# A change to a kernel

A Trainium2 kernel in raw Bass. Each change is traced through the code before it is run; then its result is given, and at the end why.

## The inputs

The reference program's inputs, by name, type and shape:

~~~text
L0_attn_a_x: float32 [4, 512, 256]
L0_attn_a_log_decay: float32 [16]
L0_attn_a_Wq: float32 [256, 256]
L0_attn_a_Wk: float32 [256, 256]
L0_attn_a_Wv: float32 [256, 256]
L0_attn_a_Wo: float32 [256, 256]
L0_attn_a_Wg1: float32 [256, 16]
L0_attn_a_Wg2: float32 [16, 256]
L0_attn_a_norm_w: float32 [256]
L0_attn_b_Wq: float32 [256, 256]
L0_attn_b_Wk: float32 [256, 64]
L0_attn_b_Wv: float32 [256, 64]
L0_attn_b_Wout: float32 [256, 256]
L0_ffn_gate_weight: float32 [32, 256]
L0_ffn_gate_up_proj: float32 [32, 192, 256]
L0_ffn_down_proj: float32 [32, 256, 96]
~~~

## The kernel

This version passes the check below. Parts that the changes do not touch are left out, as marked.

~~~python
from contextlib import ExitStack, contextmanager
import concourse.bass as bass
import numpy as np
from concourse import mybir
F32 = mybir.dt.float32
F32R = mybir.dt.float32r
I32 = mybir.dt.int32
U32 = mybir.dt.uint32
ALU = mybir.AluOpType
ACT = mybir.ActivationFunctionType
AX = mybir.AxisListType
P = 128
B, N, D = 4, 512, 256
TT = N // P
NT = B * TT
KD = D // P
H, HD = 16, 16
KV = 4
G = H // KV
PAD = 32
E, TOPK, KEEP = 32, 8, 0.8
RANKS = TOPK - 1
assert (TOPK - 1) / TOPK > KEEP
INTER = 96
QKV = D + 2 * KV * HD
ROW = D + 2 * E
# ... lines 27 to 34 stand in the diff
LATER = 11
RESULTS_AT = PARTS_AT - RESULTS * 2 * D * 4
TILES = NT * RANKS + E
COVERED[-1] = TILES
PHASES = ((1, 24), (2, 28), (3, TILES - 52))
WIDE = E * 2 * INTER
AREA = 4 * TT * H * HD + TT * QKV + 3 * 4 * TT * KV * HD
PASSES = (("hi", "hi"), ("hi", "lo"), ("lo", "hi"))
@contextmanager
def signals(nc):
    given = []
    def sem(name):
        given.append(nc.alloc_semaphore(name))
        return given[-1]
    yield sem
    nc.clear_and_free_semaphores(given)
    nc.all_engine_barrier()
class Area:
    def __init__(self, nc, ctx, name, columns):
        ctx.enter_context(nc.sbuf_tensor(name, [P, columns], F32))
        self.nc, self.name, self.end = nc, name, nc.sbuf_base
        self.start = self.end - 4 * columns
class Placer:
    def __init__(self, area, use, at=None):
        self.area, self.use, self.at = area, use, area.start if at is None else at
    def take(self, name, shape, dt):
        size = int(np.prod(shape[1:])) * 4
        v = self.area.nc.alloc_sbuf_tensor_at(f"{self.use}_{name}", shape, dt, offset=self.at)
# ... lines 63 to 65 left out
def loaded_parts(nc, ctx, name, shape):
    hi = ctx.enter_context(nc.sbuf_tensor(f"{name}_hi", shape, F32R))
# ... lines 68 to 70 left out
    def __init__(self, eng, sem, base=0):
        self.eng, self.sem, self.base, self.n = eng, sem, base, 0
# ... lines 73 to 82 left out
def product(nc, out, stationary, moving, start, stop):
    pairs = [(s, m, sp, mp) for s, m in zip(stationary, moving) for sp, mp in PASSES]
    for i, (s, m, sp, mp) in enumerate(pairs):
        last = nc.tensor.matmul(out, s.hi if sp == "hi" else s.lo, m.hi if mp == "hi" else m.lo,
                                start=start and i == 0, stop=stop and i == len(pairs) - 1,
                                skip_group_check=True)
    return last
def lightning(nc, block, signal, X, ident, ps, d, area, routing, xs_dram, tables_loaded, first_loads, x_loaded, load_down):
# ... lines 91 to 104 left out
    with ExitStack() as ctx:
        def sb(n, shape, dt=F32):
            return ctx.enter_context(nc.sbuf_tensor(f"a_{n}", shape, dt))
        def sem(n):
            return signal(f"a_{n}")
        def parts(n, shape):
# ... lines 111 to 127 left out
        left = sb("left", [P, 1])
# ... lines 129 to 136 left out
        xt = parts("xt", [P, KD, W])
# ... lines 138 to 233 left out
        def split_loaded(eng, loads, loaded):
            eng.wait_ge(loaded, 16 * len(loads))
            for w, raw, _ in loads:
                nc.scalar.copy(w.hi[:, :, :], raw[:, :, :]).then_inc(w_hi_done, 1)
        def split_rest(eng, loads, before):
            for i, (w, raw, _) in enumerate(loads):
                eng.wait_ge(w_hi_done, before + i + 1)
                nc.vector.tensor_tensor(w.lo[:, :, :], raw[:, :, :], w.hi[:, :, :].bitcast(F32),
                                        ALU.subtract).then_inc(w_lo_done, 1)
        @block.sync
        def _(sp):
# ... lines 245 to 253 left out
            sp.wait_ge(kv_sb, NT)
# ... lines 255 to 492 left out
        def _(pool):
            def mask(u, b):
# ... lines 495 to 502 left out
                rows = head_rows[:, (q % 2) * 4:(q % 2) * 4 + 4][:, :, None].broadcast_to([P, 4, P])
                nc.gpsimd.tensor_tensor(q_mask[:, q % 2, :, :], src, rows, ALU.mult).then_inc(mask_ready, 1)
# ... lines 505 to 539 left out
        def _(dve):
# ... lines 541 to 544 left out
            def project(s, g, h, b):
                if s == 0:
                    norm.scale(dve, g, x_half(g, h, b))
                if s == 1:
                    dve.wait_ge(norm.hi_ready, KD * (g + 1))
                    nc.vector.tensor_tensor(xt.lo[:, :, :], front_of(s, g).rearrange("p (k n) -> p k n", k=KD),
                                            xt.hi[:, :, :].bitcast(F32), ALU.subtract).then_inc(norm.lo_ready, KD)
# ... lines 552 to 590 left out
            def finish(n, q, b):
                c = TT * b + n
                if q == 0 and exists(c - 3):
                    dve.wait_ge(og_hi, c - 2)
                    nc.vector.tensor_tensor(og_t.lo[:, :, :], ps[:, bank_y, 0:D].rearrange("p (k n) -> p k n", k=KD),
                                            og_t.hi[:, :, :].bitcast(F32), ALU.subtract).then_inc(og_lo, 1)
                if q == 2 and exists(c - 3):
                    dve.wait_ge(y_ready, c - 2)
                    x = X[:, bass.ds(c - 3, 1), :]
                    nc.vector.tensor_tensor(x, x, ps[:, bank_y, D:2 * D][:, None, :], ALU.add).then_inc(y_added, 1)
# ... lines 601 to 609 left out
                if q == 2 and exists(c - 2):
                    rows = og[:, n % 2, :].rearrange("p (h e) -> p h e", e=HD)
# ... lines 612 to 618 left out
                if q == 3 and exists(c - 1):
                    dve.wait_ge(sq_ready, c)
                    nc.vector.tensor_reduce(ss[:, :], sq[:, :].rearrange("p (h e) -> p h e", e=HD),
                                            AX.X, ALU.add).then_inc(ss_ready, 1)
# ... lines 623 to 625 left out
                    nc.vector.tensor_scalar(ms[:, :], ss[:, :], 1.0 / HD, 1e-5, ALU.mult, ALU.add).then_inc(ms_ready, 1)
# ... lines 627 to 673 left out
        return y_added, NT
class Norm:
    def __init__(self, nc, take, signal, name, xn, tiles=TT):
        def sb(n, shape):
            return take(f"{name}_{n}", shape, F32)
        def sem(n):
            return signal(f"{name}_{n}")
        self.nc, self.xn, self.tiles = nc, xn, tiles
        self.steps = 2 * tiles + 1
# ... lines 683 to 695 left out
    def statistics(self, eng, steps, f, x):
# ... lines 697 to 704 left out
        nc.vector.tensor_tensor(self.var_eps[:, :], self.mean_var[:, :, 1], self.eps[:, :],
                                ALU.add).then_inc(self.var_ready, 1)
# ... lines 707 to 710 left out
    def scale(self, eng, f, x):
# ... lines 712 to 714 left out
        for t in range(self.tiles):
            self.nc.vector.tensor_scalar(self.xn[:, t, :], x[:, t, :], self.mean_var[:, t, 0:1],
                                         self.rstd[:, t:t + 1], ALU.subtract, ALU.mult).then_inc(self.xn_ready, 1)
# ... lines 718 to 726 left out
    def low(self, eng, f, k, xt, bank):
        eng.wait_ge(self.hi_ready, KD * f + k + 1)
        self.nc.vector.tensor_tensor(xt.lo[:, k, :], bank[:, 0:self.tiles * P], xt.hi[:, k, :].bitcast(F32),
                                     ALU.subtract).then_inc(self.lo_ready, 1)
    def wait_low(self, eng, f, k):
        eng.wait_ge(self.lo_ready, KD * f + k + 1)
class Tables:
    def __init__(self, nc, sb):
        self.upper = sb("upper", [P, P])
        self.ones = sb("ones", [P, P])
        self.w_r = sb("w_r", [P, KD, E])
        self.pad_rows = sb("pad_rows", [P, ROW])
# ... lines 739 to 742 left out
        self.expert = sb("expert", [P, CLASSES * E])
        self.first_row = sb("first_row", [P, E])
        self.carry = sb("carry", [P, E])
        self.slot = sb("slot", [P, TT])
class Routing:
# ... lines 748 to 751 left out
    RINGS = 2
    ALL = TT * RANKS
    def __init__(self, nc, take, signal, name, X, ident, tables, rows, xt, tab, pads, index):
        def sb(n, shape, dt=F32):
            return take(f"{name}_{n}", shape, dt)
        def sem(n):
            return signal(f"{name}_{n}")
        self.nc, self.X, self.ident, self.tables = nc, X, ident, tables
        self.rows, self.xt, self.tab, self.pads, self.index = rows, xt, tab, pads, index
# ... lines 761 to 777 left out
        self.ones8 = sb("ones8", [P, CLASSES * E])
        self.cum = sb("cum", [P, TT, TOPK])
        self.active = sb("active", [P, TT, RANKS])
        self.kept = sb("kept", [P, TT, RANKS])
        self.inactive = sb("inactive", [P, TT, RANKS])
        self.key = sb("key", [P, TT, TOPK])
        self.mass = sb("mass", [P, TT])
        self.mass_c = sb("mass_c", [P, TT])
        self.rmass = sb("rmass", [P, TT])
        self.rest = sb("rest", [P, TT, E + TOPK])
        self.found = sb("found", [P, TT, E])
        self.chosen = sb("chosen", [P, TT, E])
# ... lines 790 to 797 stand in the diff
        self.begin = sb("begin", [P, CLASSES, E])
        self.bound = sb("bound", [P, CLASSES, E])
        self.avail = sb("avail", [P, CLASSES, E])
        self.upto = sb("upto", [P, CLASSES, E])
        self.since = sb("since", [P, CLASSES, E])
        self.done_tiles = sb("done_tiles", [P, E])
        self.le = sb("le", [P, 2, CLASSES, E])
        self.own = sb("own", [P, 2, CLASSES, E])
        self.nth = self.own[:, 0, 0:TT, :]
        self.ahead = sb("ahead", [P, CLASSES, E])
# ... lines 808 to 823 left out
    def set_constants(self):
        nc = self.nc
        nc.vector.memset(self.prob[:, :, E:], -1.0).then_inc(self.const_set, 1)
        nc.vector.memset(self.key[:, :, RANKS:], -1.0).then_inc(self.const_set, 1)
# ... lines 828 to 833 left out
    def x_rows(self, f):
        return self.rows[:, f % self.RINGS, :, :]
# ... lines 836 to 840 left out
    def scatter(self, pool, f, k, xs):
        t, r = k // RANKS, k % RANKS
# ... lines 843 to 847 left out
    def tensor(self, pe, step, f, banks, apart=False):
        nc, ps = self.nc, banks
# ... lines 850 to 861 left out
        if step == 6:
            pe.wait_ge(self.xt_ready, KD * (f + 1))
            for k in range(KD):
                for t in range(TT):
                    ins = nc.tensor.matmul(ps[2][t * E:(t + 1) * E, 0:P], self.tables.w_r[:, k, :],
# ... lines 867 to 870 left out
            pe.wait_ge(self.rows_sb, f + 1)
            nc.tensor.transpose(ps[2][:, P:2 * P], self.logit_rows[:, :], self.ident[:, :]).then_inc(self.logit_ready, 1)
        if step == 11:
            pe.wait_ge(self.chosen_ready, f + 1)
            out = ps[3][:, 0:TT * E]
            nc.tensor.matmul(out, self.tables.upper[:, :], self.chosen[:, :, :], start=True, stop=False)
            nc.tensor.matmul(out, self.tables.ones[:, :], self.before[:, 0:TT, :], start=False, stop=True)
# ... lines 878 to 883 stand in the diff
        if step in (4, 5):
            k = step - 4
            act.wait_ge(self.turned, KD * f + k + 1)
            nc.scalar.copy(self.xt[:, k, :], banks[k]).then_inc(self.xt_ready, 1)
        if step == 6:
            act.wait_ge(self.rows_ready, f + 1)
            nc.scalar.copy(self.logit_rows[:, :], banks[2][:, 0:P]).then_inc(self.rows_sb, 1)
# ... lines 891 to 893 left out
    def vector(self, dve, step, f, banks):
        nc, tables = self.nc, self.tables
        steps = Steps(dve, self.vec)
        steps.n = self.vec_n
        def each(v, n):
            return v[:, :, None].broadcast_to([P, TT, n])
        if step == 0:
            for t in range(TT):
                steps(nc.vector.bn_stats(self.stats[:, t, :], self.X[:, f * TT + t, :]))
# ... lines 903 to 906 left out
            nc.vector.tensor_scalar(self.var_eps[:, :], self.mean_var[:, :, 1], 1e-5, None,
                                    ALU.add).then_inc(self.var_ready, 1)
        if step == 2:
            dve.wait_ge(self.rstd_ready, f + 1)
            if f >= self.RINGS:
                dve.wait_ge(self.scattered[f - self.RINGS], 16 * self.ALL)
            rows = self.x_rows(f)
            for t in range(TT):
                nc.vector.tensor_scalar(rows[:, t, 0:D], self.X[:, f * TT + t, :], self.mean_var[:, t, 0:1],
                                        self.rstd[:, t:t + 1], ALU.subtract, ALU.mult).then_inc(self.xn_ready, 1)
        if step == self.TURN_LOGITS:
            dve.wait_ge(self.logit_ready, f + 1)
            logit = banks[2][:, P:P + TT * E].rearrange("p (t e) -> p t e", e=E)
            steps(nc.vector.tensor_reduce(self.top[:, :], logit, AX.X, ALU.max))
            steps.settle()
            nc.vector.tensor_tensor(self.shift[:, :, :], logit, each(self.top, E),
                                    ALU.subtract).then_inc(self.shifted, 1)
        if step == 7:
            dve.wait_ge(self.const_set, self.CONSTANTS)
            dve.wait_ge(self.exp_done, f + 1)
            steps(nc.vector.tensor_reduce(self.den[:, :], self.ex[:, :, :], AX.X, ALU.add))
# ... lines 928 to 935 left out
        if step == 8:
            for t in range(TT):
                steps(nc.vector.tensor_copy(self.key[:, t, 0:RANKS], self.best[:, t, 0:RANKS]))
# ... lines 939 to 943 left out
            src = tables.carry[:, :] if f == 0 else self.before[:, TT, :]
            steps(nc.vector.tensor_copy(self.before[:, 0, :], src))
# ... lines 946 to 948 left out
            for t in range(TT):
                steps(nc.vector.tensor_tensor(self.before[:, t + 1, :], self.before[:, t, :], self.chosen[:, t, :],
                                              ALU.add))
# ... lines 952 to 954 left out
            nc.vector.tensor_reduce(self.total[:, :], self.best[:, :, :], AX.X,
                                    ALU.add).then_inc(self.chosen_ready, 1)
        if step == 9:
# ... lines 958 to 965 left out
            steps(nc.vector.tensor_tensor_scan(self.nth.rearrange("p t e -> p (t e)"),
                                               self.ones8[:, 0:TT * E],
                                               self.chosen[:, :, :].rearrange("p t e -> p (t e)"), 0.0, ALU.mult,
                                               ALU.add))
            for t in range(TT):
                steps(nc.vector.tensor_tensor_scan(self.cum[:, t, :], self.ones8[:, 0:TOPK], self.renorm[:, t, :],
                                                   0.0, ALU.mult, ALU.add))
            steps.settle()
            steps(nc.vector.tensor_scalar(self.active[:, :, 1:RANKS], self.cum[:, :, 0:RANKS - 1], KEEP, None,
                                          ALU.is_lt))
            steps.settle()
        if step == 10:
            steps(nc.vector.scalar_tensor_tensor(out=self.x_rows(f)[:, :, D + E:ROW], in0=self.nth,
                                                 scalar=float(f * TT * P * RANKS), in1=each(tables.slot, E),
                                                 op0=ALU.add, op1=ALU.add))
            steps(nc.vector.tensor_tensor(self.kept[:, :, :], self.best[:, :, 0:RANKS], self.active[:, :, :], ALU.mult))
            steps(nc.vector.tensor_scalar(self.inactive[:, :, :], self.active[:, :, :], -1.0, None, ALU.add))
            steps.settle()
            steps(nc.vector.tensor_reduce(self.mass[:, :], self.kept[:, :, :], AX.X, ALU.add))
            steps(nc.vector.tensor_tensor(self.key[:, :, 0:RANKS], self.kept[:, :, :], self.inactive[:, :, :], ALU.add))
# ... lines 986 to 991 left out
            steps(nc.vector.tensor_tensor(self.found[:, :, :], self.prob[:, :, 0:E], self.rest[:, :, 0:E],
                                          ALU.subtract))
            steps.settle()
            steps(nc.vector.tensor_tensor(self.x_rows(f)[:, :, D:D + E], self.found[:, :, :], each(self.rmass, E),
                                          ALU.mult))
        if step == 12:
            dve.wait_ge(self.pos_ready, f + 1)
            steps.settle()
# ... lines 1000 to 1006 stand in the diff
                steps(nc.vector.max(self.placed8[:, t, :], self.place[:, t, :]))
            steps.settle()
            nc.vector.tensor_scalar(self.index[:, f, :, :], self.placed8[:, :, 0:RANKS], -1.0, None,
                                    ALU.add).then_inc(self.index_ready, 1)
            if f == B - 1:
                dve.wait_ge(self.counted, f + 1)
                nc.vector.tensor_scalar(self.pads[:, :], self.count[:, 0, :], -1.0, None, ALU.add).then_inc(self.padded, 1)
# ... lines 1014 to 1016 left out
        for n, (after, tiles) in enumerate(PHASES):
            if after == f and step in (14, 15, 16):
                self.list_tiles(dve, step, n, tiles)
    def tiles_of(self, steps, dst, count, more):
        nc = self.nc
        steps(nc.vector.tensor_scalar(self.counts[:, 0, :], count, float(more), None, ALU.add))
        steps.settle()
        steps(nc.vector.tensor_scalar(self.counts[:, 1, :], self.counts[:, 0, :], P.bit_length() - 1, None,
                                      ALU.arith_shift_right))
        steps.settle()
        steps(nc.vector.tensor_copy(dst, self.counts[:, 1, :]))
        steps.settle()
    def count_tiles(self, dve, f):
        nc, tables = self.nc, self.tables
        steps = Steps(dve, self.lst)
# ... lines 1032 to 1045 stand in the diff
        steps = Steps(dve, self.lst)
        steps.n = self.lst_n
        final = n == len(PHASES) - 1
        Q = (1, 2, CLASSES)[n]
        def flat(v):
            return v[:, 0:Q, :].rearrange("p q e -> p (q e)")
        def each(v, q=Q):
            return v[:, None, :].broadcast_to([P, q, E])
        if step == 14:
            if n == 0:
                steps(nc.vector.tensor_copy(self.bound[:, 0, :], self.whole[:, :]))
            if n == 1:
                steps(nc.vector.tensor_tensor(self.bound[:, 0, :], self.covered[:, 0, :], self.whole[:, :], ALU.min))
                steps(nc.vector.tensor_copy(self.bound[:, 1, :], self.whole[:, :]))
            if n == 2:
                steps(nc.vector.tensor_copy(self.bound[:, :, :], self.covered[:, :, :]))
# ... lines 1062 to 1067 left out
            steps(nc.vector.tensor_tensor(flat(self.avail), flat(self.bound), flat(self.begin), ALU.subtract))
# ... lines 1069 to 1071 left out
            steps(nc.vector.tensor_tensor_scan(flat(self.upto), self.ones8[:, 0:Q * E], flat(self.avail), 0.0, ALU.mult,
                                               ALU.add))
            steps.settle()
            steps(nc.vector.tensor_tensor(flat(self.since), flat(self.upto), flat(self.avail), ALU.subtract))
# ... lines 1076 to 1078 left out
        def twice(v):
            return flat(v)[:, None, :].broadcast_to([P, 2, Q * E])
        if step == 15:
            iota = tables.iota[:, :, None].broadcast_to([P, 2, Q * E])
            steps(nc.vector.tensor_tensor(both(self.le), twice(self.upto), iota, ALU.is_le))
            steps(nc.vector.tensor_tensor(both(self.own), twice(self.since), iota, ALU.is_le))
            steps(nc.vector.tensor_tensor(flat(self.ahead), flat(self.begin), flat(self.since), ALU.subtract))
            steps.settle()
            steps(nc.vector.tensor_tensor(both(self.own), both(self.own), both(self.le), ALU.subtract))
            steps(nc.vector.scalar_tensor_tensor(out=self.ahead[:, 0:Q, :], in0=self.ahead[:, 0:Q, :], scalar=float(P),
                                                 in1=each(tables.first), op0=ALU.mult, op1=ALU.add))
            steps.settle()
        if step == 16:
            steps(nc.vector.tensor_tensor(both(self.le), both(self.own),
                                          tables.expert[:, None, 0:Q * E].broadcast_to([P, 2, Q * E]), ALU.mult))
            steps(nc.vector.tensor_reduce(self.valid[:, :], both(self.own), AX.X, ALU.add))
            steps.settle()
            steps(nc.vector.tensor_reduce(self.eid[:, :], both(self.le), AX.X, ALU.add))
            steps(nc.vector.tensor_tensor(both(self.own), both(self.own), twice(self.ahead), ALU.mult))
            steps.settle()
            steps(nc.vector.tensor_reduce(self.row[:, :], both(self.own), AX.X, ALU.add))
            steps(nc.vector.tensor_tensor(self.valid[:, :], self.valid[:, :], tables.shift[:, :], ALU.mult))
            steps.settle()
            steps(nc.vector.tensor_tensor(self.row[:, :], self.row[:, :], self.valid[:, :], ALU.add))
            if not final:
                steps(nc.vector.tensor_scalar(flat(self.used), flat(self.since), -1.0, float(tiles), ALU.mult, ALU.add))
# ... lines 1105 to 1107 left out
                for q in range(Q):
                    steps(nc.vector.scalar_tensor_tensor(out=self.done_tiles[:, :], in0=self.used[:, q, :], scalar=0.0,
                                                         in1=self.done_tiles[:, :], op0=ALU.max, op1=ALU.add))
                    steps.settle()
            steps.settle()
            steps(nc.vector.tensor_copy(self.tab[:, n, 0:2], self.eid[:, :]))
            nc.vector.tensor_tensor(self.tab[:, n, 2:4], self.row[:, :], tables.dummy[:, :], ALU.add).then_inc(self.listed, 1)
        self.lst_n = steps.n
# ... lines 1116 to 1127 stand in the diff
    def wait_free(self, eng, u):
        if u >= RESULTS:
            eng.wait_ge(self.scattered[self.at(u)], 32 * (u // RESULTS))
    def wait_scattered(self, eng, pairs):
        for u in range(max(0, pairs - RESULTS), pairs):
            eng.wait_ge(self.scattered[self.at(u)], 32 * (u // RESULTS + 1))
    def scatter(self, pool, u):
        i = self.at(u)
        for j in range(2):
            self.nc.gpsimd.indirect_dma_start(
# ... lines 1138 to 1156 stand in the diff
def experts(nc, ident, ps, name, routing, w_gu, w_d, xs_dram, results, steps_at, scatters_at, results_at, loads_at,
            adds_at, out_rows, wait_weights, shared):
    RING = 8
    PAIRS = TILES // 2
    LAST = len(PHASES) - 1
    GU = 2 * INTER
    FLUSH = 4
    PADS_AT = 11
# ... lines 1165 to 1171 stand in the diff
            return ctx.enter_context(nc.sbuf_tensor(f"{name}_{n}", shape, dt))
        def sem(n):
            return signal(f"{name}_{n}")
        xs = sb("xs", [P, RING, 2, ROW])
        xts = sb("xts", [P, 2, 2 * KD * P])
        gate = sb("gate", [P, 2, 2, INTER])
        h = sb("h", [P, 2, 2, P])
        hts = sb("hts", [P, 2, 2 * P])
        loaded = [sem(f"loaded{i}") for i in range(RING)]
# ... lines 1181 to 1186 left out
        starts = [sum(tiles for _, tiles in PHASES[:n]) // 2 for n in range(len(PHASES))]
        assert nc.sbuf_base <= RESULTS_AT
        block = shared.body
        def wait_before(eng):
            eng.wait_ge(shared.finished, shared.count)
        def place(u):
            n = max(n for n, start in enumerate(starts) if start <= u)
            return n, u - starts[n]
        def from_list(eng, engine, u, first, most):
# ... lines 1196 to 1198 left out
            return nc.values_load_multi_w_load_instructions(
                routing.tab[at:at + 1, n, first:first + 2], engines=[engine], min_val=0, max_val=most,
                skip_runtime_bounds_check_because="the list is clipped to the experts and their rows")[1]
# ... lines 1202 to 1206 left out
        def _(sp):
            def load(u):
# ... lines 1209 to 1214 left out
                if u >= RING:
                    sp.wait_ge(h_ready, u - RING + 1)
                for j, row in enumerate(rows_of(sp, u)):
                    sp.dma_start(xs[:, u % RING, j, :], xs_dram[bass.ds(row, P), :]).then_inc(loaded[u % RING], 16)
            def store_pads(first, count):
                if first == 0:
                    sp.wait_ge(routing.padded, 1)
                rows = nc.values_load_multi_w_load_instructions(
                    routing.pads[0:1, first:first + count], engines=[mybir.EngineType.SP], min_val=0,
                    max_val=DUMMY - P, skip_runtime_bounds_check_because="an expert has at most every token")[1]
                for row in rows:
                    sp.dma_start(xs_dram[bass.ds(row, P), :],
                                 routing.tables.pad_rows[:, :]).then_inc(pads_stored, 16)
            def load_results(t):
# ... lines 1229 to 1236 stand in the diff
            wait_before(sp)
            wait_weights(sp)
            for u in range(PAIRS + 6 * TT):
                if u < PAIRS:
                    load(u)
                nth = (u - PADS_AT) // PADS_EVERY
                if (u - PADS_AT) % PADS_EVERY == 0 and 0 <= nth < E // PADS:
                    store_pads(PADS * nth, PADS)
# ... lines 1245 to 1251 stand in the diff
        def _(pe):
            def turn(u):
                pe.wait_ge(loaded[u % RING], 32 * (u // RING + 1))
                if u >= 2:
                    pe.wait_ge(xt_sb, u - 1)
                for j in range(2):
                    for k in range(KD):
                        o = (KD * j + k) * P
                        ins = nc.tensor.transpose(ps[:, bank_x[u % 2], o:o + P], xs[:, u % RING, j, k * P:(k + 1) * P],
# ... lines 1261 to 1290 left out
            held = {}
# ... lines 1292 to 1296 left out
            for u in range(PAIRS + FLUSH):
                if u < PAIRS:
                    turn(u)
                if 0 <= u - 1 < PAIRS:
                    held[u - 1] = gate_up(u - 1)
                if 0 <= u - 2 < PAIRS:
                    turn_hidden(u - 2)
                if 0 <= u - 3 < PAIRS:
                    down(u - 3, held.pop(u - 3))
# ... lines 1306 to 1310 left out
        def _(act):
# ... lines 1312 to 1327 left out
            def keep_result(u):
                act.wait_ge(down_ready, u + 1)
                results.wait_free(act, u)
                nc.scalar.copy(results.ys[:, results.at(u), :, :],
# ... lines 1332 to 1347 left out
        def _(dve):
            def gated(u):
                experts = experts_of(dve, mybir.EngineType.DVE, u)
                dve.wait_ge(loaded[u % RING], 32 * (u // RING + 1))
                results.wait_free(dve, u)
                i = results.at(u)
                for j in range(2):
                    nc.vector.tensor_copy(results.slots[:, i, j:j + 1], xs[:, u % RING, j, bass.ds(experts[j] + D + E, 1)])
# ... lines 1356 to 1360 left out
                for j in range(2):
                    share = xs[:, u % RING, j, bass.ds(experts[j] + D, 1)]
# ... lines 1363 to 1376 left out
        def _(pool):
# ... lines 1378 to 1389 left out
            if out_rows is None:
                results.wait_scattered(pool, PAIRS - LATER)
def attention(nc, block, signal, X, ident, ps, d, area, turned_area, routing, xs_dram, results, load_down):
    PAIRS = H // 2
    SRC = 4 * HD
    GROUP = TT * 2
    UNITS = KV * GROUP
    ROT = D + KV * HD
    HEADS = H + KV
    STEPS = UNITS // 2
    RING = 4
# ... lines 1401 to 1403 left out
    with ExitStack() as ctx:
        def sb(n, shape, dt=F32):
            return ctx.enter_context(nc.sbuf_tensor(f"b_{n}", shape, dt))
        def sem(n):
            return signal(f"b_{n}")
# ... lines 1409 to 1514 left out
        def _(sp):
# ... lines 1516 to 1518 left out
            for t in range(TT, NT):
                if t == 3 * TT:
                    results.wait_scattered(sp, TILES // 2)
# ... lines 1522 to 1527 left out
        def _(pe):
# ... lines 1529 to 1546 left out
            def turn(f, i):
# ... lines 1548 to 1559 left out
                for t in range(TT):
                    rows = q_stack[:, t * H + 2 * i:t * H + 2 * i + 2, :].rearrange("p r c -> p (r c)")
# ... lines 1562 to 1568 left out
            def logits(u, b):
# ... lines 1570 to 1578 left out
                for j in range(2):
                    rows = slice(j * SRC, (j + 1) * SRC)
# ... lines 1581 to 1669 left out
        def _(act):
# ... lines 1671 to 1702 left out
            def body(b, more):
                for u in range(UNITS):
# ... lines 1705 to 1711 left out
                    if u == 0 and first(b):
                        results.wait_scattered(act, TILES // 2)
# ... lines 1714 to 1762 left out
        def _(dve):
            half = HD // 2
            def rotate(t, f, steps):
                def table(v, o, n):
                    return v[:, t, None, o:o + n].broadcast_to([P, HEADS, n])
                rows, cos_term, sin_term = (v[:, t, 0:ROT].rearrange("p (h e) -> p h e", e=HD)
# ... lines 1769 to 1780 left out
            def prepare(slot, f, done):
                steps = Steps(dve, vec, f * VEC)
                steps.n = done
                if slot == 0:
                    dve.wait_ge(results.added, TT * (f + 1))
# ... lines 1786 to 1798 left out
                if slot == 10 + TT:
                    steps.settle()
                    nc.vector.tensor_scalar(mean_sq[:, 0, :], ssq[:, 0, :], 1.0 / D, 1e-6, ALU.mult, ALU.add)
                    nc.vector.tensor_scalar(mean_sq[:, 1, :], ssq[:, 1, :], 1.0 / (KV * HD), 1e-6, ALU.mult,
                                            ALU.add).then_inc(mean_ready, 1)
                if 11 <= slot < 11 + TT:
                    rotate(slot - 11, f, steps)
                if 12 <= slot < 12 + TT:
                    t = slot - 12
                    steps(nc.vector.tensor_tensor(raw[:, t, 0:ROT], term1[:, t, :], term2[:, t, :], ALU.add))
                if slot == 11 + TT:
                    steps.settle()
                if slot == 17:
                    dve.wait_ge(rrms_ready, f + 1)
                    nc.vector.tensor_tensor(raw_q, raw_q, rrms[:, 0, :, None].broadcast_to([P, TT, D]), ALU.mult)
                    nc.vector.tensor_tensor(raw_k, raw_k, rrms[:, 1, :, None].broadcast_to([P, TT, KV * HD]),
                                            ALU.mult).then_inc(rotated, 1)
                if slot == 23:
                    dve.wait_ge(q_hi, 2 * f + 1)
                    dve.wait_ge(rotated, f + 1)
                    for c in (2, 3):
                        ins = nc.vector.tensor_tensor(q_rows[:, :, :, c * HD:(c + 1) * HD], by_head(raw_q),
                                                      q_rows[:, :, :, 0:HD], ALU.subtract)
                    ins.then_inc(q_stacked, 1)
                if slot == 24:
                    dve.wait_ge(q_hi, 2 * (f + 1))
                    dve.wait_ge(k_hi, 4 * (f + 1))
                    for r in range(4):
                        ins = nc.vector.tensor_tensor(k_rows[:, :, :, r, 1, :], by_head(raw_k), k_rows[:, :, :, 0, 0, :],
                                                      ALU.subtract)
# ... lines 1829 to 1847 left out
            def normalise(g, b):
# ... lines 1849 to 1854 left out
                nc.vector.tensor_tensor(by_head(heads[:, :, :])[:, :, g * G:(g + 1) * G, :], values[:, :, :, 0:HD],
                                        rsum[:, :, :, None].broadcast_to([P, TT, G, HD]),
                                        ALU.mult).then_inc(head_ready, 1)
            def add_out(y, b):
                dve.wait_ge(y_ready, 2 * b + y + 1)
                x = X[:, bass.ds(b * TT + 2 * y, 2), :]
                nc.vector.tensor_tensor(x, x, project_bank(y, b).rearrange("p (t n) -> p t n", t=2),
                                        ALU.add).then_inc(y_added, 1)
            def finish(slot, b):
# ... lines 1864 to 1867 left out
                if slot in (5, 8):
                    y = 0 if slot == 5 else 1
                    dve.wait_ge(heads_hi, 2 * b + y + 1)
                    nc.vector.tensor_tensor(heads_t.lo[:, :, :],
                                            heads_bank(y, b).rearrange("p (k n) -> p k n", k=KD),
                                            heads_t.hi[:, :, :].bitcast(F32), ALU.subtract).then_inc(heads_lo, 1)
# ... lines 1874 to 1877 left out
            def body(b, more):
                done = 0
                for u in range(UNITS):
# ... lines 1881 to 1890 left out
                    if more:
                        done = prepare(u, b + 1, done)
# ... lines 1893 to 1896 left out
                    for t in adds_at(u, b):
                        results.add(dve, t)
            done = 0
            routing.set_constants()
            for slot in range(UNITS):
                for t in adds_at(slot, -1):
                    results.add(dve, t)
                if slot == 23:
                    dve.wait_ge(zeroed, 2)
                done = prepare(slot, 0, done)
                if slot == 5:
                    dve.wait_ge(w_hi_done, 1)
                    nc.vector.tensor_tensor(w_qkv.lo[:, :], w_qkv_raw[:, :], w_qkv.hi[:, :].bitcast(F32),
                                            ALU.subtract).then_inc(w_lo_done, 1)
            dve.wait_ge(w_hi_done, 2)
            nc.vector.tensor_tensor(w_out.lo[:, :, :], w_out_raw[:, :, :], w_out.hi[:, :, :].bitcast(F32),
                                    ALU.subtract).then_inc(w_lo_done, 1)
# ... lines 1914 to 1917 left out
def program(nc, d, out):
    x_rows = d["x"].rearrange("b (t p) n -> p (b t) n", p=P)
    out_rows = out.rearrange("b (t p) n -> p (b t) n", p=P)
    with ExitStack() as ctx:
        signal = ctx.enter_context(signals(nc))
        def sb(n, shape, dt=F32):
            return ctx.enter_context(nc.sbuf_tensor(n, shape, dt))
        X = sb("X", [P, NT, D])
        ident = sb("ident", [P, P])
        ps = ctx.enter_context(nc.psum_tensor("ps", [P, 8, N], F32))
        w_gu = sb("w_gu", [P, KD, WIDE])
        area = Area(nc, ctx, "area", AREA)
# ... lines 1930 to 1935 stand in the diff
        pads = sb("pads", [P, E], I32)
        index = sb("index", [P, B, TT, RANKS], I32)
        xs_dram = nc.dram_tensor("expert_rows", (STORED, ROW), F32, kind="Internal").ap()
# ... lines 1939 to 1945 stand in the diff
        down_loaded = {use: signal(f"down_loaded_{use}") for use in ("f", "g")}
        loads = [(tables.upper[:, :], d["upper"]), (tables.w_r[:, :, :].rearrange("p k n -> p (k n)"), d["Wr"]),
                 (tables.iota[:, :], d["iota"]), (tables.first_row[:, :], d["first_row"]),
                 (tables.carry[:, :], d["carry"]),
                 (tables.shift[:, :], d["shift"]), (tables.dummy[:, :], d["dummy"]), (tables.first[:, :], d["first"]),
                 (tables.expert[:, :], d["expert"]), (tables.ones[:, :], d["all_ones"]), (tables.slot[:, :], d["slot"])]
        Routing.TABLES = len(loads)
        def load_down(sp, use):
            sp.dma_start(w_d[use][:, :], d["Wdown"]).then_inc(down_loaded[use], 16)
        def first_loads(sp, part):
            if part == 0:
                sp.dma_start(X[:, 0:TT, :], x_rows[:, 0:TT, :]).then_inc(x_loaded[0], 16)
                return
            sp.dma_start(X[:, TT:NT, :], x_rows[:, TT:NT, :]).then_inc(x_loaded[1], 16)
            for dst, src in loads:
                sp.dma_start(dst, src).then_inc(tables_loaded, 16)
            sp.dma_start(tables.pad_rows[:, :], d["pad_rows"]).then_inc(pad_loaded, 16)
            sp.dma_start(w_gu[:, :, :], d["Wgu"].rearrange("p (k n) -> p k n", k=KD)).then_inc(gu_loaded, 16)
            sp.wait_ge(pad_loaded, 16)
            sp.dma_start(xs_dram[DUMMY:STORED, :].rearrange("(b p) n -> p b n", p=P),
                         tables.pad_rows[:, None, :].broadcast_to([P, E, ROW])).then_inc(dummy_stored, 16)
        together = {"f": ((0, 1, 2, 4, 5, 6, 3, 7), (8,), (9, 11), (10, 12), (13,), (14,), (15,), (16,)),
                    "g": ((0, 1, 2, 4, 5, 6, 3, 7, 8, 9, 11, 10, 12), (), (13,), (), (14,), (), (15,), (), (16,))}
        placed = {use: 1 + max(u for u, steps in enumerate(together[use]) if 12 in steps) for use in together}
        listed = ((14,), (15,), (16,))
        def steps_at(u, held):
            use = "f" if held else "g"
            if held and placed[use] <= u < placed[use] + len(listed):
                for step in listed[u - placed[use]]:
                    yield step, B - 2
                return
            at = u - len(listed) if held and u >= placed[use] else u
            if at < len(together[use]):
                for step in together[use][at]:
                    yield step, B - 1
        def scatters_at(u, scattered, use):
            left = (Routing.ALL - scattered) // 2
            if u < left:
                yield B - 2, scattered + 2 * u
                yield B - 2, scattered + 2 * u + 1
            at = 2 * (u - max(left, placed[use]))
            if left <= u and 0 <= at < Routing.ALL:
                yield B - 1, at
                yield B - 1, at + 1
        def early_pairs(scattered, use):
            return 2 if (Routing.ALL - scattered) // 2 <= placed[use] + 1 else 0
        def results_at(u, scattered, last):
            use = "g" if last else "f"
            left = max((Routing.ALL - scattered) // 2, placed[use])
            pairs = TILES // 2 if last else TILES // 2 - LATER
            early = early_pairs(scattered, use)
            if u == left - 1:
                for v in range(early):
                    yield v
            if u == left + Routing.ALL // 2:
                for v in range(early, pairs):
                    yield v
        def sums_at(u, last):
            first, every, count = (59, 3, NT) if last else (66, 2, TT)
            at = u - first
            if at >= 0 and at % every != every - 1:
                t = at // every * (every - 1) + at % every
                if t < count:
                    yield t
        def loads_at(u, last):
            return sums_at(u - 3, last)
        def weights_ready(use):
            def wait(eng):
                eng.wait_ge(gu_loaded, 16)
                eng.wait_ge(down_loaded[use], 16)
# ... lines 2016 to 2027 stand in the diff
                                                tables_loaded, first_loads, x_loaded, lambda sp: load_down(sp, "f"))
                    scattered = 4
                else:
                    finished, count = attention(nc, block, of_routing, X, ident, ps, d, area, turned_area, routing, xs_dram,
                                                held_results, lambda sp: load_down(sp, "g"))
                    scattered = 18
                final = use == "g"
                shared = Shared(block, of_routing, finished, count, final)
                experts(nc, ident, ps, use, routing, w_gu, w_d[use], xs_dram, results,
                        lambda u: steps_at(u, not final),
                        lambda u: scatters_at(u, scattered, use), lambda u: results_at(u, scattered, final),
                        lambda u: loads_at(u, final), lambda u: sums_at(u, final), out_rows if final else None,
                        weights_ready(use), shared)
                held_results = results
# ... lines 2042 to 2047 left out
def constants():
# ... lines 2049 to 2053 left out
    c["ahead"] = np.broadcast_to((i + 1).astype(f), (P, P)).copy()
    c["left"] = (P - 1 - i).astype(f)[:, None].copy()
    c["upper"] = (i[:, None] < i[None, :]).astype(f)
    c["all_ones"] = np.ones((P, P), f)
    i2 = 2 * i[:, None] + np.arange(2)[None, :]
    c["iota"] = i2.astype(f)
    c["first_row"] = np.broadcast_to((np.arange(E) * ROOM + 1).astype(f), (P, E)).copy()
    c["carry"] = c["first_row"] * (i == 0).astype(f)[:, None]
    c["dummy"] = (DUMMY + P * np.maximum(i2 - (PHASES[-1][1] - E), 0)).astype(f)
    c["shift"] = (P * i2).astype(f) - c["dummy"]
    c["first"] = c["first_row"] - f(1)
    c["expert"] = np.broadcast_to(np.tile(np.arange(E), CLASSES).astype(f), (P, CLASSES * E)).copy()
    c["pad_rows"] = np.zeros((P, ROW), f)
    c["pad_rows"][:, D + E:] = NOWHERE
    t = np.arange(TT)
    c["slot"] = (RANKS * (t[None, :] * P + i[:, None]) - RANKS * t[None, :] - 1).astype(f)
# ... lines 2070 to 2077 left out
def layout(v):
# ... lines 2079 to 2084 left out
    a["norm_w"] = np.broadcast_to(v[p + "norm_w"], (P, D))
    a["ld_heads"] = np.broadcast_to(v[p + "log_decay"], (P, H))
# ... lines 2087 to 2095 left out
def kernel(**inputs):
# ... lines 2097 to 2105 left out
    return r.results[0]["out_0"]
~~~

## The check

Each version is built for the chip and then run in the instruction-level simulator with its race detector on. The run must end, and the outputs must be finite and agree with the reference within bounds. A version can fail by a data race, a semaphore race, a deadlock, NaN or inf, wrong values, a read of memory that it has not written, or a refusal by the build. The simulator fills memory that was never written with NaN and refuses most reads of bytes that still belong to an earlier tile.

## Change 1, to the kernel above

~~~diff
--- before.py
+++ after.py
@@ -27,8 +27,8 @@
 ROOM = NT * P + P
 DUMMY = E * ROOM
 NOWHERE = 1 << 20
-CLASSES = 4
-COVERED = [int(n * TT * RANKS) + (E if n < B else 0) for n in (2, 3, 3.5, B)]
+CLASSES = 5
+COVERED = [int(n * TT * RANKS) + (E if n < B else 0) for n in (2, 3, 3.5, 3.75, B)]
 STORED = DUMMY + E * P
 PARTS_AT = 212960
 RESULTS = 19
@@ -790,8 +790,8 @@
         self.before = sb("before", [P, TT + 1, E])
         self.place = self.found
         self.placed8 = self.cum
-        self.count = sb("count", [P, 2, E])
-        self.real = sb("real", [P, 2, E])
+        self.count = sb("count", [P, 3, E])
+        self.real = sb("real", [P, 3, E])
         self.counts = sb("counts", [P, 2, E], I32)
         self.covered = sb("covered", [P, CLASSES, E])
         self.whole = sb("whole", [P, E])
@@ -878,6 +878,8 @@
             nc.tensor.matmul(ps[3][:, TT * E:(TT + 1) * E], self.tables.ones[:, :], self.before[:, TT, :],
                              start=True, stop=True)
             nc.tensor.matmul(ps[3][:, (TT + 1) * E:(TT + 2) * E], self.tables.ones[:, :], self.before[:, TT // 2, :],
+                             start=True, stop=True)
+            nc.tensor.matmul(ps[3][:, (TT + 2) * E:(TT + 3) * E], self.tables.ones[:, :], self.before[:, TT - 1, :],
                              start=True, stop=True).then_inc(self.pos_ready, 1)
     def scalar(self, act, step, f, banks):
         nc = self.nc
@@ -1000,7 +1002,7 @@
             steps(nc.vector.tensor_tensor(self.place[:, :, :], banks[3][:, 0:TT * E].rearrange("p (t e) -> p t e", e=E),
                                           self.chosen[:, :, :], ALU.mult))
             nc.vector.tensor_copy(self.count[:, :, :],
-                                  banks[3][:, TT * E:(TT + 2) * E].rearrange("p (c e) -> p c e", e=E)
+                                  banks[3][:, TT * E:(TT + 3) * E].rearrange("p (c e) -> p c e", e=E)
                                   ).then_inc(self.counted, 1)
             steps.settle()
             for t in range(TT):
@@ -1032,14 +1034,14 @@
         steps.n = self.lst_n
         dve.wait_ge(self.counted, f + 1)
         steps(nc.vector.tensor_tensor(self.real[:, :, :], self.count[:, :, :],
-                                      tables.first_row[:, None, :].broadcast_to([P, 2, E]), ALU.subtract))
+                                      tables.first_row[:, None, :].broadcast_to([P, 3, E]), ALU.subtract))
         steps.settle()
         if f < B - 1:
             self.tiles_of(steps, self.covered[:, f - 1, :], self.real[:, 0, :], P - 1)
             self.tiles_of(steps, self.whole[:, :], self.real[:, 0, :], 0)
         else:
-            self.tiles_of(steps, self.covered[:, f - 1, :], self.real[:, 1, :], P - 1)
-            self.tiles_of(steps, self.covered[:, f, :], self.real[:, 0, :], P - 1)
+            for n, c in enumerate((1, 2, 0)):
+                self.tiles_of(steps, self.covered[:, f - 1 + n, :], self.real[:, c, :], P - 1)
         self.lst_n = steps.n
     def list_tiles(self, dve, step, n, tiles):
         nc, tables = self.nc, self.tables
@@ -1116,12 +1118,12 @@
     def wait_tiles(self, eng, n):
         eng.wait_ge(self.listed, n + 1)
 class Results:
-    RING = 2
     FOLDS = RANKS.bit_length()
     def __init__(self, nc, sem, X, ys, slots, parts, y_dram):
         self.nc, self.X, self.ys, self.slots, self.parts, self.y_dram = nc, X, ys, slots, parts, y_dram
+        self.ring = len(parts)
         self.scattered = [sem(f"scattered{i}") for i in range(RESULTS)]
-        self.loaded = [sem(f"loaded{i}") for i in range(self.RING)]
+        self.loaded, self.rest_loaded = [sem(f"loaded{i}") for i in range(self.ring)], sem("rest_loaded")
         self.folded, self.added = sem("folded"), sem("added")
     def at(self, u):
         return (u - TILES // 2) % RESULTS
@@ -1138,19 +1140,40 @@
                 self.y_dram, bass.IndirectOffsetOnAxis(self.slots[:, i, j:j + 1].bitcast(U32), 0), self.ys[:, i, j, :],
                 None, bounds_check=NT * P * RANKS - 1, oob_is_err=False).then_inc(self.scattered[i], 16)
     def load(self, sp, t):
-        if t >= self.RING:
-            sp.wait_ge(self.added, t - self.RING + 1)
+        i = t % self.ring
+        if t >= self.ring:
+            sp.wait_ge(self.added, t - self.ring + 1)
         rows = self.y_dram[t * P * RANKS:(t + 1) * P * RANKS, :].rearrange("(p r) n -> p r n", r=RANKS)
-        sp.dma_start(self.parts[:, t % self.RING, :, :], rows).then_inc(self.loaded[t % self.RING], 16)
+        if t < NT - 1:
+            sp.dma_start(self.parts[i], rows).then_inc(self.loaded[i], 16)
+            return
+        half = (RANKS + 1) // 2
+        sp.dma_start(self.parts[i][:, 0:half, :], rows[:, 0:half, :]).then_inc(self.loaded[i], 16)
+        sp.dma_start(self.parts[i][:, half:RANKS, :], rows[:, half:RANKS, :]).then_inc(self.rest_loaded, 16)
     def add(self, dve, t):
-        dve.wait_ge(self.loaded[t % self.RING], 16 * (t // self.RING + 1))
-        parts, left = self.parts[:, t % self.RING, :, :], RANKS
-        for fold in range(self.FOLDS):
-            pairs, left = left // 2, (left + 1) // 2
-            self.nc.vector.tensor_tensor(parts[:, 0:pairs, :], parts[:, 0:pairs, :], parts[:, left:left + pairs, :],
-                                         ALU.add).then_inc(self.folded, 1)
-            dve.wait_ge(self.folded, self.FOLDS * t + fold + 1)
-        self.nc.vector.tensor_tensor(self.X[:, t, :], self.X[:, t, :], parts[:, 0, :], ALU.add).then_inc(self.added, 1)
+        i = t % self.ring
+        parts, left = self.parts[i], RANKS
+        if t < NT - 1:
+            dve.wait_ge(self.loaded[i], 16 * (t // self.ring + 1))
+            for fold in range(self.FOLDS):
+                pairs, left = left // 2, (left + 1) // 2
+                self.nc.vector.tensor_tensor(parts[:, 0:pairs, :], parts[:, 0:pairs, :], parts[:, left:left + pairs, :],
+                                             ALU.add).then_inc(self.folded, 1)
+                dve.wait_ge(self.folded, self.FOLDS * t + fold + 1)
+            self.nc.vector.tensor_tensor(self.X[:, t, :], self.X[:, t, :], parts[:, 0, :], ALU.add).then_inc(self.added, 1)
+            return
+        done = self.FOLDS * t
+        dve.wait_ge(self.loaded[i], 16 * (t // self.ring + 1))
+        self.nc.vector.tensor_tensor(parts[:, 0:2, :], parts[:, 0:2, :], parts[:, 2:4, :], ALU.add).then_inc(self.folded, 1)
+        dve.wait_ge(self.folded, done + 1)
+        self.nc.vector.tensor_tensor(parts[:, 0, :], parts[:, 0, :], parts[:, 1, :], ALU.add).then_inc(self.folded, 1)
+        dve.wait_ge(self.folded, done + 2)
+        self.nc.vector.tensor_tensor(parts[:, 3, :], self.X[:, t, :], parts[:, 0, :], ALU.add).then_inc(self.folded, 1)
+        dve.wait_ge(self.folded, done + 3)
+        dve.wait_ge(self.rest_loaded, 16)
+        self.nc.vector.tensor_tensor(parts[:, 3:5, :], parts[:, 3:5, :], parts[:, 5:7, :], ALU.add).then_inc(self.folded, 1)
+        dve.wait_ge(self.folded, done + 4)
+        self.nc.vector.tensor_tensor(self.X[:, t, :], parts[:, 3, :], parts[:, 4, :], ALU.add).then_inc(self.added, 1)
 class Shared:
     def __init__(self, block, signal, finished, count, routed_first):
         self.body, self.sem, self.finished, self.count, self.routed_first = block, signal, finished, count, routed_first
@@ -1165,7 +1188,7 @@
     PADS = 4
     PADS_EVERY = 2
     assert PADS_AT + PADS_EVERY * (E // PADS - 1) < (TILES - PHASES[-1][1]) // 2
-    LOADED = [COVERED[sum(t >= n for n in (2 * TT, 3 * TT, 3 * TT + TT // 2))] // 2 for t in range(NT)]
+    LOADED = [(COVERED[sum(t >= n for n in (2 * TT, 3 * TT, 3 * TT + TT // 2, NT - 1))] + 1) // 2 for t in range(NT)]
     with ExitStack() as ctx:
         signal = shared.sem
         def sb(n, shape, dt=F32):
@@ -1229,8 +1252,8 @@
                 if t == 0 or LOADED[t] > LOADED[t - 1]:
                     results.wait_scattered(sp, LOADED[t])
                 results.load(sp, t)
-                if out_rows is not None and t >= results.RING:
-                    store(t - results.RING)
+                if out_rows is not None and t >= results.ring:
+                    store(t - results.ring)
             def store(t):
                 sp.wait_ge(results.added, t + 1)
                 sp.dma_start(out_rows[:, t, :], results.X[:, t, :]).then_inc(out_stored, 16)
@@ -1245,7 +1268,7 @@
                 for t in loads_at(u):
                     load_results(t)
             if out_rows is not None:
-                for t in range(NT - results.RING, NT):
+                for t in range(NT - results.ring, NT):
                     store(t)
                 sp.wait_ge(out_stored, 16 * NT)
         @block.tensor
@@ -1930,6 +1953,7 @@
         w_d = {use: Placer(area, use).take("w_d", [P, E * D], F32) for use in ("f", "g")}
         tables = Tables(nc, sb)
         rows = sb("route_rows", [P, Routing.RINGS, TT, ROW])
+        rows_at = nc.sbuf_base - 4 * Routing.RINGS * TT * ROW
         turned_area = Area(nc, ctx, "turned_area", KD * N)
         route_xt = Placer(turned_area, "route").take("xt", [P, KD, N], F32)
         tab = sb("tab", [P, len(PHASES), 4], I32)
@@ -1939,7 +1963,10 @@
         y_dram = nc.dram_tensor("result_rows", (NT * P * RANKS, D), F32, kind="Internal").ap()
         slots = sb("result_slots", [P, RESULTS, 2], I32)
         ys = nc.alloc_sbuf_tensor_at("ys", [P, RESULTS, 2, D], F32, offset=RESULTS_AT)
-        parts = nc.alloc_sbuf_tensor_at("parts", [P, Results.RING, RANKS, D], F32, offset=PARTS_AT)
+        parts = nc.alloc_sbuf_tensor_at("parts", [P, 2, RANKS, D], F32, offset=PARTS_AT)
+        in_rows = nc.alloc_sbuf_tensor_at("parts_in_rows", [P, RANKS, D], F32, offset=rows_at)
+        rings = {"f": [parts[:, n, :, :] for n in range(2)],
+                 "g": [parts[:, n, :, :] for n in range(2)] + [in_rows[:, :, :]]}
         x_loaded = [signal(f"x_loaded{i}") for i in range(2)]
         tables_loaded, pad_loaded = signal("tables_loaded"), signal("pad_loaded")
         gu_loaded, dummy_stored = signal("gu_loaded"), signal("dummy_stored")
@@ -2016,12 +2043,13 @@
                 eng.wait_ge(dummy_stored, 16)
             return wait
         for use in ("f", "g"):
-            with signals(nc) as of_routing, ExitStack() as held:
+            with ExitStack() as held:
+                of_routing = held.enter_context(signals(nc)) if use == "f" else signal
                 def take(n, shape, dt=F32):
                     return held.enter_context(nc.sbuf_tensor(n, shape, dt))
                 routing = Routing(nc, take, of_routing, f"{use}_route", X, ident, tables, rows, route_xt, tab, pads,
                                   index)
-                results = Results(nc, lambda n: signal(f"{use}_result_{n}"), X, ys, slots, parts, y_dram)
+                results = Results(nc, lambda n: signal(f"{use}_result_{n}"), X, ys, slots, rings[use], y_dram)
                 block = held.enter_context(nc.Block())
                 if use == "f":
                     finished, count = lightning(nc, block, of_routing, X, ident, ps, d, area, routing, xs_dram,
~~~

### Trace

1. The diff, hunk by hunk.
 - Constants: `CLASSES` 4 to 5, and a 3.75 entry in `COVERED`.
 - Routing buffers: `count` and `real` grow to 3 rows.
 - Step 11: a third count matmul into `ps[3]`; `pos_ready` moves onto it.
 - Step 12: the count copy is 3E wide.
 - `count_tiles`: `real` has 3 rows; the last batch fills three `covered` rows.
 - `Results`: `ring` comes from `len(parts)`; new semaphore `rest_loaded`; the last tile is loaded in two DMAs and added in a new order.
 - `LOADED`: one more threshold, rounded up.
 - SP: stores lag by `results.ring`.
 - `rows_at` and `parts_in_rows`: a third part for use g, laid over `route_rows`.
 - Use loop: g takes its routing semaphores from the program-level `signal`.

2. Constants. TILES = 16·7+32 = 144. `COVERED` = 56+32=88, 84+32=116, 98+32=130, 105+32=137, then 144. `LOADED` uses thresholds 8, 12, 14, 15: t=0..7 gives 44, t=8..11 gives 58, t=12,13 gives 65, t=14 gives 69, t=15 gives 72. Is 69 enough for the odd 137? 69 pairs hold 138 tiles, so yes; a floor would have lost one.

3. Matmul. `before[:, t+1] = before[:, t] + chosen[:, t]`, so `before[:, TT-1]` counts three tiles of the batch, which is 3.75 batches at f=3. The `chosen_ready` wait already covers it, because `before` up to TT is read by the neighbouring matmul. Output columns are 192..223 of `banks[3]`, within 512 fp32. Does `start=True` damage the neighbours? The Trainium skill's PSUM page says it clears bits over the bank, not data, and the accumulating pair has already stopped. `pos_ready` sits on the last matmul, and the TensorE page says matmuls complete in program order. The DVE copy reads 128..223 after `pos_ready`. Whether `banks[3]` is that wide in each caller is on left-out lines.

4. Class order. At f=3 the pairs (n,c) are (0,1), (1,2), (2,0): `covered[2]` = half batch, `covered[3]` = three quarters, `covered[4]` = all. This agrees with 3.5, 3.75, B. f=1 and f=2 still fill rows 0 and 1. All five rows are written before the final phase copies `covered[:, :, :]`. Each `tiles_of` settles after its writes, so reuse of `counts` is ordered.

5. Final list. Q=5, Q·E=160. `ones8`, `expert`, `upto`, `since`, `begin`, `avail`, `le`, `own` and `ahead` are sized by CLASSES; the constant `expert` tiles CLASSES copies. `nth` takes `own[:, 0, 0:4, :]`, still contiguous. Lines 1062 to 1067 and `both` are left out, and the diff leaves them generic.

6. Space. Growth in the printed buffers: `expert`, `ones8`, `count`, `real`, `covered`, `ahead` add 128 bytes each (768); five class buffers add 640; `le` and `own` add 512: 1920 bytes. `assert nc.sbuf_base <= RESULTS_AT` compares with 212960−38912 = 174048. The total cannot be formed from the printed lines.

7. Last tile's sum. Load: half=4, rows 0..3 increment `loaded[i]`, rows 4..6 increment `rest_loaded`. Add, with done=45: rows 0,1 += 2,3 (46); row 0 += row 1 (47); row 3 = X + row 0 (48); then `rest_loaded` ≥ 16; rows 3,4 += 5,6 (49); X = row 3 + row 4. Total: X+0+1+2+3+5+4+6, all seven once. Does writing row 3 collide with the second DMA? That DMA writes rows 4..6 only. Each same-engine dependency has a `folded` wait. Tiles 0..14 end at 45, as the formula expects.

8. `loaded` counts. Ring 3, t=15: i=0, wait 96; t=0,3,6,9,12,15 give six DMAs of 16, which is 96. Ring 2 in f: i=1, wait 128, eight DMAs. A reload of a slot waits `added` ≥ t−ring+1, and that add followed the slot's `loaded` wait, so two DMAs never share a semaphore in flight. `rest_loaded` receives 16 once per `Results`.

9. SP order in g. `loads_at` puts t=0 at u=62, t=2 at 65, t=14 at 83, t=15 at 84, below 96. Can the waits on 65, 69 and 72 pairs block an expert load still to be issued? t=8 falls at u=74, after load(71); earlier tiles need only 44 pairs. Load t waits add t−3, which comes earlier than before. Stores: t=3..15 stores 0..12, then 13..15, 16 in all, matching `16 * NT`.

10. `parts_in_rows`. `route_rows` takes 2·4·320·4 = 10240 bytes; `rows_at` is its start, computed directly after allocation. The third part takes 7168 bytes, covering ring slot 0 and part of slot 1. Does t=2's load overwrite rows that the batch 2 or 3 scatters still read? At u=65 SP has also passed wait_scattered(44). Pairs from 26 on belong to the final list, made from batch 3's counts, and their rows in `xs_dram` need batch 3's scatters landed; SP issues those loads itself. The exact wait is in left-out 1209 to 1214. On the pool side, `results_at` issues the pairs only at `left + Routing.ALL // 2`, after the last row scatter is issued. PE's transposes of `rows` precede logits, `chosen` and the index that gates the scatters. Nothing writes `rows` afterwards in g.

11. Is the third part ever used while f's results are live? Attention loads through `held_results`, with ring 2 of the old `parts`. Only g's `Results` has `in_rows`, and its tiles begin after `wait_before` on `shared.finished`. Every byte read from it was written by its load.

12. Semaphore scope. For f, `held` enters `signals` first, so LIFO exit ends the block, frees tensors, then clears and barriers: the old order. For g the semaphores are cleared by the outer `signals` at program end, after the block's exit; formerly its own clear stood at the same place. Can g start with stale values? g allocates after f's clear and barrier. Pending increments at the end: `out_stored`, `rest_loaded`, `loaded` and the last `scattered` are waited for. At most three semaphores more exist.

13. Forecast. Arithmetic, counts and orders close. The riskiest new access is the t=2 load into `route_rows`, closed by SP's passage through the final-phase loads and wait_scattered(44). Remaining doubt is the unseen space margin against 174048, the width of `banks[3]`, and the unprinted scatter wait. A pass is expected.

Verdict before the run: it passes the check (chance of passing: 78 in 100).

### Result

The version passed the check. It also gave the right result on a Trainium2 chip.

## Why change 1 passed

A near version failed with a semaphore race:

~~~text
SemaphoreRace: DVE (I-16742) waits for semaphore $151 f_result_loaded0 >= 128, which can be met by SP (I-13769) (incremented it to 128) and also by SP (I-13772) (incremented it to 144): on hardware the wait may pass after either.
~~~

From that version to this one:

~~~diff
--- before.py
+++ after.py
@@ -1124,5 +1124,5 @@
         self.ring = len(parts)
         self.scattered = [sem(f"scattered{i}") for i in range(RESULTS)]
-        self.loaded = [sem(f"loaded{i}") for i in range(self.ring)]
+        self.loaded, self.rest_loaded = [sem(f"loaded{i}") for i in range(self.ring)], sem("rest_loaded")
         self.folded, self.added = sem("folded"), sem("added")
     def at(self, u):
@@ -1150,7 +1150,5 @@
         half = (RANKS + 1) // 2
         sp.dma_start(self.parts[i][:, 0:half, :], rows[:, 0:half, :]).then_inc(self.loaded[i], 16)
-        sp.dma_start(self.parts[i][:, half:RANKS, :], rows[:, half:RANKS, :]).then_inc(self.loaded[(i + 1) % self.ring], 16)
-    def times(self, i):
-        return len(range(i, NT, self.ring))
+        sp.dma_start(self.parts[i][:, half:RANKS, :], rows[:, half:RANKS, :]).then_inc(self.rest_loaded, 16)
     def add(self, dve, t):
         i = t % self.ring
@@ -1166,5 +1164,5 @@
             return
         done = self.FOLDS * t
-        dve.wait_ge(self.loaded[i], 16 * self.times(i))
+        dve.wait_ge(self.loaded[i], 16 * (t // self.ring + 1))
         self.nc.vector.tensor_tensor(parts[:, 0:2, :], parts[:, 0:2, :], parts[:, 2:4, :], ALU.add).then_inc(self.folded, 1)
         dve.wait_ge(self.folded, done + 1)
@@ -1173,5 +1171,5 @@
         self.nc.vector.tensor_tensor(parts[:, 3, :], self.X[:, t, :], parts[:, 0, :], ALU.add).then_inc(self.folded, 1)
         dve.wait_ge(self.folded, done + 3)
-        dve.wait_ge(self.loaded[(i + 1) % self.ring], 16 * (self.times((i + 1) % self.ring) + 1))
+        dve.wait_ge(self.rest_loaded, 16)
         self.nc.vector.tensor_tensor(parts[:, 3:5, :], parts[:, 3:5, :], parts[:, 5:7, :], ALU.add).then_inc(self.folded, 1)
         dve.wait_ge(self.folded, done + 4)
~~~

The easiest place to break is the completion count of tile 15, the only tile loaded by two DMAs. `load` waits `added >= t - ring + 1`, so a tile's load waits only for the previous user of its own slot. With ring 2 in f, tile 15's load may start after tile 13 is added, while tile 14's load and its wait are still open.

In the near version the second half of tile 15 incremented `loaded[(i + 1) % self.ring]`. With i = 1 that is `loaded[0]`, which tiles 0, 2, ..., 14 bring to 8·16 = 128. DVE's wait for tile 14 is `loaded0 >= 128`, and the extra DMA takes it to 144. The message reports this: I-13769 (likely tile 14's load) and I-13772 (likely the second half) can both meet I-16742.

This version sends that half to `rest_loaded`, which gets one increment of 16 and has one wait, `rest_loaded, 16`. Each `loaded[i]` then serves one slot, whose next load waits for the add that followed the earlier wait.

The message states the rule. The Trainium skill's DMA page gives the chip's reason: two DMAs in flight on one semaphore can fill each other's count, since up to 16 engines each add 1. The near version on a chip is not run.

The trace in hindsight. The forecast was right. Steps 7 and 8 decide it: step 7 puts rows 4..6 on `rest_loaded`, and step 8 finds that "two DMAs never share a semaphore in flight", with six DMAs for 96 in g and eight for 128 in f.



Step 13 named the load into `route_rows` as the riskiest access; the near run shows that the split load's semaphore was the other sharp place, which step 8 had closed. Steps 3, 5, 6 and 10 rested partly on left-out lines: the width of `banks[3]`, `both`, the space total and the scatter wait. The build and the simulator run settle these for the check; the right result on the chip is a separate fact.

To carry over. When one load is split into two DMAs, check that the added half's semaphore is not one on which a neighbouring slot's load and wait may still be open: here the slot guard orders only loads of the same slot.
